# A change to a kernel

A Trainium2 kernel in raw Bass. Each change is traced through the code before it is run; then its result is given, and at the end why.

## The inputs

From the reference program:

~~~python
kernel_name = 'mk_hybrid_d1_jaxref_r8_df8f7e'
~~~

The reference program's inputs, by name, type and shape:

~~~text
L0_attn_a_hidden_state: float32 [4, 512, 128]
L0_attn_a_Wq: float32 [128, 32]
L0_attn_a_bq: float32 [32]
L0_attn_a_Wk: float32 [128, 32]
L0_attn_a_bk: float32 [32]
L0_attn_a_Wv: float32 [128, 32]
L0_attn_a_bv: float32 [32]
L0_attn_a_Wg: float32 [128, 32]
L0_attn_a_bg: float32 [32]
L0_attn_a_Wo: float32 [32, 128]
L0_attn_a_bo: float32 [128]
L0_attn_b_in_proj_w: float32 [128, 512]
L0_attn_b_conv_w: float32 [256, 4]
L0_attn_b_conv_b: float32 [256]
L0_attn_b_x_proj_w: float32 [256, 40]
L0_attn_b_dt_proj_w: float32 [8, 256]
L0_attn_b_dt_proj_b: float32 [256]
L0_attn_b_A_log: float32 [256, 16]
L0_attn_b_D_skip: float32 [256]
L0_attn_b_out_proj_w: float32 [256, 128]
L0_ffn_Wqkv: float32 [6, 128, 3072]
L0_ffn_q_scale: float32 [6, 64]
L0_ffn_k_scale: float32 [6, 64]
L0_ffn_Wo: float32 [6, 1024, 128]
L0_ffn_ln_g: float32 [6, 128]
L0_ffn_ln_b: float32 [6, 128]
L0_ffn_W1: float32 [6, 128, 682]
L0_ffn_b1: float32 [6, 682]
L0_ffn_W2: float32 [6, 341, 128]
L0_ffn_b2: float32 [6, 128]
~~~

## The kernel

This version passes the check below. Parts that the changes do not touch are left out, as marked.

~~~python
import numpy as np
import concourse.bass as bass
from concourse import mybir
from contextlib import ExitStack
F32 = mybir.dt.float32
F32R = mybir.dt.float32r
BF16 = mybir.dt.bfloat16
I32 = mybir.dt.int32
ALU = mybir.AluOpType
ACT = mybir.ActivationFunctionType
AX = mybir.AxisListType
P = 128
B, T, D = 4, 512, 128
EPS = 1e-5
DEPTH, HEADS, DH, WIN = 6, 16, 64, 32
INNER = HEADS * DH
HP = HEADS // 2
# ... lines 18 to 20 left out
TILES = T // P
WPT = P // WIN
# ... lines 23 to 26 left out
WQ = 3 * INNER // 4
# ... lines 28 to 31 left out
MASKED = -1e30
# ... lines 33 to 40 left out
def cnt(it, per_unit, j, k=0):
    return it * (TILES * per_unit) + (per_unit * j + k)
def wait(eng, sem, value):
    if isinstance(value, int) and value <= 0:
        return
    eng.wait_ge(sem, value)
def build(nc, a):
    ctx = ExitStack()
    with ctx:
# ... lines 50 to 55 left out
        ident = sb("ident", [P, P])
# ... lines 57 to 61 left out
        rsq_3kk = sb("rsq_3kk", [P, 2 * HEADS])
        CONSTS = ((ident, "ident"), (center, "center"), (mean, "mean"), (onehot, "onehot"), (maskrow, "maskrow"))
# ... lines 64 to 72 left out
        psum = ctx.enter_context(nc.psum_tensor("psum", [P, 8, CH], F32))
        proj_ps = [psum[:, 0, :], psum[:, 1, :]]
        tr_ps = [psum[:, 2, :], psum[:, 3, :]]
        s_ps = [psum[:, 4, :], psum[:, 5, :]]
        o_ps = [psum[:, 6, :], psum[:, 7, :]]
# ... lines 78 to 87 left out
        wqkv_hi = sb("wqkv_hi", [P, 2, 3 * INNER], F32R)
        wqkv_lo = sb("wqkv_lo", [P, 2, 3 * INNER], F32R)
        wqkv_staged = sb("wqkv_staged", [P, 1, WQ])
        fctx = ctx.enter_context(ExitStack())
        def fsb(name, shape, dt=F32):
            return fctx.enter_context(nc.sbuf_tensor(name, shape, dt))
        def ffn_buffers():
            m = {}
            m["wh"], m["wl"], m["wst"] = wqkv_hi, wqkv_lo, wqkv_staged
            m["wo"] = fsb("wo", [P, HP, D])
            m["w1"] = fsb("w1", [P, 2 * DI])
            m["w2"] = fsb("w2", [P, 3, D])
            m["vec"] = fsb("layer_vectors", [P, NVEC])
            m["rot"] = fsb("rot_base", [P, TILES, 4 * DH])
            m["rots"] = fsb("rot_scaled", [P, TILES, 4 * DH])
            m["qks"] = fsb("qk_scale", [P, 4 * DH])
# ... lines 104 to 107 left out
            m["qk"] = fsb("qk_rows", [P, 2, 2 * INNER])
            m["ss"] = fsb("sumsq", [P, 2 * HEADS])
            m["ny"] = fsb("newton_y", [P, 2 * HEADS])
            m["nt"] = fsb("newton_t", [P, 2 * HEADS])
            m["hs"] = fsb("minus_sumsq", [P, 2 * HEADS])
            m["rn"] = fsb("rnorm", [P, 2, 2 * HEADS])
            m["v"] = fsb("v_rows", [P, 2, 2, HP * DH])
            m["vp"] = fsb("v_pairs", [P, 2, WPT, HP * DH])
            m["qt"] = fsb("q_t", [P, HP, P])
            m["kt"] = fsb("k_t", [P, HP, WIN + T])
            m["mx"] = fsb("minus_row_max", [P, 2, HP])
            m["p"] = fsb("probs", [P, HP, 2, 2 * WIN])
# ... lines 120 to 126 stand in the diff
            return m
        m = ffn_buffers()
        fctx.close()
        def gla_buffers():
# ... lines 131 to 133 left out
            gb["wo"] = fsb("gla_wo", [P, B, D])
# ... lines 135 to 150 left out
        def mamba_buffers():
# ... lines 152 to 159 left out
            mb["wout"] = fsb("mb_out_w", [P, 2, D])
# ... lines 161 to 167 left out
            mb["hi"] = fsb("mb_hi", [3 * XPW, T], BF16)
# ... lines 169 to 188 left out
        gs = {n: sem("g_" + n) for n in (
            "in", "zero", "proj_mm", "proj_ev", "spread_sel", "gather_sel", "vb_mm", "kv", "st", "sq", "sum_mm", "o_ev",
            "out_mm")}
        ms = {n: sem("m_" + n) for n in (
            "in", "zero", "a1", "a2", "in_mm", "x_ev", "z_ev", "conv", "u_ev", "xd_mm", "xd_ev", "split", "dt_mm",
            "dt_ev", "abs", "exp", "poly", "du", "da", "b_mm", "c_mm", "bu", "h", "c_ev", "hc", "y_mm", "yo",
# ... lines 195 to 203 stand in the diff
        vp_sem = [S["vp0"], S["vp1"]]
        def pe_proj(it, u, c):
            layer = (it + u // TILES) // B
            if c == 0:
                nc.tensor.wait_ge(S["xs_lo"], cnt(it, 1, u, 1))
                nc.tensor.wait_ge(S["wconv"], layer * B + B)
            if c < 2:
                wait(nc.tensor, S["v_ev"], cnt(it, 2, u, c - 1))
            else:
                wait(nc.tensor, S["sq_done"], cnt(it, QKC, u, c - 1))
                wait(nc.tensor, S["m_done"], cnt(it, QKC, u, c - 1))
            cols = slice(c * CH, (c + 1) * CH)
            xh, xl = m["xh"][:, u % 2, :], m["xl"][:, u % 2, :]
            wh, wl = m["wh"][:, layer % 2, cols], m["wl"][:, layer % 2, cols]
# ... lines 218 to 236 stand in the diff
                if g >= 2:
                    nc.tensor.wait_ge(S["qkT_ev"], cnt(it, 4, u, g - 1))
                elif after:
                    nc.tensor.wait_ge(S["pT_ev"], cnt(it, 2, u - 2, g + 1))
                for i in range(4):
                    last = nc.tensor.transpose(tr_ps[g % 2][:, i * P:(i + 1) * P],
# ... lines 243 to 256 stand in the diff
                                               m["p"][:, hp, :, :].rearrange("p a k -> p (a k)"),
                                               ident[:, :])
                last.then_inc(S["pT_mm"], 1)
        def pe_scores(it, u, half):
            t = u % TILES
            if half == 0:
                nc.tensor.wait_ge(S["qkT_ev"], cnt(it, 4, u, 4))
                for g in range(2):
                    wait(nc.tensor, S["exp1_done" if g else "sub_done"], cnt(it, 1, u))
                    nc.tensor.matmul(s_ps[g], onehot[64 * g:64 * g + 64, 1 if t == 0 else 0, :],
                                     maskrow[64 * g:64 * g + 64, :], start=True, stop=False,
                                     skip_group_check=True)
            for hp in range(4 * half, 4 * half + 4):
                for par in range(2):
                    rows = slice(64 * par, 64 * par + 64)
                    for w in range(WPT):
                        last = nc.tensor.matmul(
                            s_ps[par][WIN * w:WIN * w + WIN, 64 * hp:64 * hp + 64],
                            m["qt"][rows, hp, WIN * w:WIN * w + WIN],
                            m["kt"][rows, hp, t * P + WIN * w:t * P + WIN * w + 2 * WIN],
                            start=False, stop=True, skip_group_check=True)
# ... lines 278 to 328 stand in the diff
            if j > 0:
                nc.tensor.wait_ge(S["h_done"], 2 * e + j)
                nc.tensor.wait_ge(S["gelu_done"], 3 * e + j)
            at, n = DT_TILES[j]
            nc.tensor.matmul(o_ps[1][:n, :], m["w1"][:, DI + at:DI + at + n], m["xn"][:, :], start=True, stop=True)
# ... lines 334 to 340 stand in the diff
                last = nc.tensor.matmul(o_ps[0], m["w2"][:n, j, :], m["h"][:n, j, :], start=(j == 0), stop=(j == 2))
            last.then_inc(S["d5_mm"], 1)
        def pe_pv_banks(e, u):
            if u == 0:
                nc.tensor.wait_ge(S["d1_ev"], e + 1)
            elif u == 1:
                nc.tensor.wait_ge(S["xc_ev"], 2 * (e + 1))
                nc.tensor.wait_ge(S["std_done"], e + 1)
            elif u == 2:
# ... lines 350 to 352 left out
        def pe_body(it, mlp, ahead):
            for u in range(TILES):
                o_free = cnt(it, 2, u)
                proj, nxt, prev = ahead or u + 2 < TILES, ahead or u + 1 < TILES, mlp or u > 0
                if nxt:
                    pe_qk_t(it, u + 1, prev, (0, 1))
                if proj:
                    pe_proj(it, u + 2, 1)
                if mlp and u == 1:
                    pe_center(it - 1, o_free)
                if mlp and u == 3:
                    pe_up(it - 1, 1, o_free)
                if nxt:
                    pe_qk_t(it, u + 1, prev, (2, 3))
                if mlp and u == 2:
# ... lines 368 to 375 stand in the diff
                    pe_proj(it, u + 2, 3)
                if mlp and u == 0:
                    pe_wo(it - 1, 0)
                if mlp and u == 1:
# ... lines 380 to 386 stand in the diff
                    pe_proj(it, u + 2, 4)
                if mlp and u == 0:
                    pe_wo(it - 1, 1)
                if mlp and u == 3:
                    pe_down(it - 1, o_free)
                if nxt:
# ... lines 393 to 400 left out
        def pe_ffn(first):
# ... lines 402 to 409 left out
            pe_body(first, False, True)
            if first == 0:
                pe_body(1, True, True)
# ... lines 413 to 419 stand in the diff
            pe_var(last, 0)
            nc.tensor.wait_ge(S["std_done"], last + 1)
            pe_rstd(last, 0)
# ... lines 423 to 425 left out
        def act_square(it, u, c):
            nc.scalar.wait_ge(S["qkv_mm"], cnt(it, NCH, u, c + 1))
            wait(nc.scalar, S["red_done"], cnt(it, QKC, u, c - 1))
            nc.scalar.activation(m["sq"][:, c % 2, :], proj_ps[c % 2], ACT.Square).then_inc(S["sq_done"], 1)
        def act_v(it, u, c):
            nc.scalar.wait_ge(S["qkv_mm"], cnt(it, NCH, u, QKC + c + 1))
            if c == 0:
# ... lines 433 to 448 stand in the diff
            for g in groups:
                nc.scalar.wait_ge(S["qkT_mm"], cnt(it, 4, u, g + 1))
                hp = 4 * (g % 2)
                out = (m["qt"][:, hp:hp + 4, :] if g < 2
                       else m["kt"][:, hp:hp + 4, WIN + t * P:WIN + (t + 1) * P])
                nc.scalar.activation(out, tr_ps[g % 2].rearrange("p (i q) -> p i q", i=4), ACT.Copy)\
                    .then_inc(S["qkT_ev"], 1)
# ... lines 456 to 476 stand in the diff
            wait(nc.scalar, S["xn1"], e)
            nc.scalar.activation(ln_xc[:, :], o_ps[0], ACT.Copy).then_inc(S["xc_ev"], 1)
            wait(nc.scalar, S["d3_mm"], e)
            nc.scalar.activation(ln_sq[:, :], o_ps[0], ACT.Square).then_inc(S["xc_ev"], 1)
        def act_std(e):
            nc.scalar.wait_ge(S["d3_mm"], e + 1)
            wait(nc.scalar, S["rstd_done"], e)
            nc.scalar.activation(ln_col_std[:, :], o_ps[1][:, 0:TILES], ACT.Sqrt, bias=eps_t[:, :])\
                .then_inc(S["std_done"], 1)
        def act_gelu(e, j):
            n = DT_TILES[j][1]
            nc.scalar.wait_ge(S["d4_mm"], 3 * e + j + 1)
            if j == 0:
                nc.scalar.wait_ge(S["vec_in"], (e + 1) * 16)
# ... lines 491 to 494 left out
            nc.scalar.activation(m["gl"][:n, j % 2, :], o_ps[1][:n, :], ACT.Gelu,
                                 bias=m["vec"][:n, 5 + j:6 + j]).then_inc(S["gelu_done"], 1)
        def act_body(it, mlp, ahead):
            for u in range(TILES):
                proj, nxt, prev = ahead or u + 2 < TILES, ahead or u + 1 < TILES, mlp or u > 0
                if nxt:
# ... lines 501 to 505 left out
                if nxt:
                    act_qk_t(it, u + 1, (2, 3))
                if mlp and u == 1:
# ... lines 509 to 516 stand in the diff
                    act_std(it - 1)
                if mlp and u == 2:
                    act_gelu(it - 1, 0)
                if mlp and u == 3:
# ... lines 521 to 525 left out
                    act_v(it, u + 2, 1)
                if nxt:
                    act_exp_odd(it, u + 1)
                if ahead or u + 3 < TILES:
# ... lines 530 to 535 stand in the diff
                for c in range(QKC):
                    act_square(first, u, c)
                for c in range(2):
                    act_v(first, u, c)
# ... lines 540 to 542 left out
            act_exp_even(first, 0)
            act_body(first, False, True)
            if first == 0:
                act_body(1, True, True)
# ... lines 547 to 553 stand in the diff
                act_gelu(last, j)
        V = nc.vector
        def dve_xs(it, u):
            t, b = u % TILES, (it + u // TILES) % B
# ... lines 558 to 560 left out
            V.tensor_scalar(m["xh"][:, u % 2, :], src, 1.0, None, ALU.mult).then_inc(S["xs_hi"], 1)
# ... lines 562 to 564 left out
        def dve_tables(layer, half):
            V.wait_ge(S["qks_in"], (layer + 1) * 16)
            tiles = slice(2 * half, 2 * half + 2)
            wait(V, S["m_done"], (layer * B - 1) * (TILES * QKC) + (2 * half + 2) * QKC)
            V.tensor_tensor(m["rots"][:, tiles, :], m["rot"][:, tiles, :],
                            m["qks"][:, :].unsqueeze(1).to_broadcast([P, 2, 4 * DH]), ALU.mult)\
                .then_inc(S["rots_done"], 1)
        def dve_rotate(layer, j, u, chunks):
            it, t = layer * B + j, u % TILES
            if t % 2 == 0 and chunks[0] == 0:
                V.wait_ge(S["rots_done"], 2 * layer + (2 * ((j + u // TILES) // B) + t // 2 + 1))
            for c in chunks:
                o = 2 * DH * (c // 2)
                ps = proj_ps[c % 2].rearrange("p (h e) -> p h e", e=DH).unsqueeze(1).to_broadcast([P, 2, HC, DH])
                cos_sin = m["rots"][:, t, o:o + 2 * DH].rearrange("p (a e) -> p a e", a=2).unsqueeze(2)\
                    .to_broadcast([P, 2, HC, DH])
                V.wait_ge(S["sq_done"], cnt(it, QKC, u, c + 1))
                wait(V, S["add_done"], cnt(it, QKC, u, c - 1))
                V.tensor_tensor(m["mm"][:, c % 2, :, :].rearrange("p a (h e) -> p a h e", e=DH), ps, cos_sin, ALU.mult)\
                    .then_inc(S["m_done"], 1)
                V.tensor_reduce(m["ss"][:, HC * c:HC * c + HC],
                                m["sq"][:, c % 2, :].rearrange("p (h e) -> p h e", e=DH), AX.X, ALU.add)\
                    .then_inc(S["red_done"], 1)
        SEED, STEPS = 6, 4
        def dve_rnorm(it, u):
            n = [0]
            def link(ins):
                n[0] += 1
                ins.then_inc(S["seed"], 1)
                if n[0] < SEED:
                    V.wait_ge(S["seed"], cnt(it, SEED, u, n[0]))
            ss, hs, y, t_ = m["ss"][:, :], m["hs"][:, :], m["ny"][:, :], m["nt"][:, :]
            V.wait_ge(S["red_done"], cnt(it, QKC, u, QKC))
            wait(V, S["newton"], cnt(it, STEPS, u))
            link(V.tensor_scalar(hs, ss, 1e-24, -RSQ_C, ALU.max, ALU.mult))
            link(V.tensor_scalar(y.bitcast(I32), hs.bitcast(I32), -0.5, float(MAGIC - 2 ** 30), ALU.mult, ALU.add))
            link(V.tensor_tensor(t_, y, y, ALU.mult))
            link(V.tensor_tensor(ss, t_, hs, ALU.mult))
            link(V.scalar_tensor_tensor(t_, ss, 10.0 / 3.0, ss, ALU.add, ALU.mult))
            link(V.scalar_tensor_tensor(y, t_, 5.0, y, ALU.add, ALU.mult))
        def dve_softmax_in(it, u):
            V.wait_ge(S["s_mm"], cnt(it, 2, u, 2))
            wait(V, S["exp1_done"], cnt(it, 1, u))
            V.tensor_reduce(m["mx"][:, :, :], psum[:, 4:6, :].rearrange("p g (h k) -> p g h k", k=2 * WIN), AX.X, ALU.max,
                            negate=True).then_inc(S["max_done"], 1)
# ... lines 610 to 634 stand in the diff
            V.wait_ge(S["d1_mm"], e + 1)
            for rows, x in stream(e % B):
                last_ = V.tensor_tensor(x, o_ps[0][rows, :], x, ALU.add)
            last_.then_inc(S["d1_ev"], 1)
        def dve_rstd(e):
# ... lines 640 to 644 left out
            V.scalar_tensor_tensor(ln_diag, ident[:, :].unsqueeze(1).to_broadcast([P, TILES, P]), float(P),
                                   ln_col_rstd[:, :].unsqueeze(2).to_broadcast([P, TILES, P]), ALU.mult, ALU.mult)\
                .then_inc(S["diag_done"], 1)
        def dve_norm(e):
            V.wait_ge(S["vec_in"], (e + 1) * 16)
            V.wait_ge(S["d6_mm"], e + 1)
            wait(V, S["d4_mm"], 3 * e)
            V.scalar_tensor_tensor(m["xn"][:, :], ln_xc[:, :], m["vec"][:, 0:1], o_ps[1], ALU.mult, ALU.mult)\
                .then_inc(S["xn1"], 1)
            V.wait_ge(S["xn1"], e + 1)
            V.tensor_scalar(m["xn"][:, :], m["xn"][:, :], m["vec"][:, 1:2], None, ALU.add).then_inc(S["xn2"], 1)
        def dve_hidden(e, j):
# ... lines 657 to 659 left out
            V.scalar_tensor_tensor(m["h"][:n, j, :], o_ps[0][:n, :], m["vec"][:n, 2 + j:3 + j], m["gl"][:n, j % 2, :],
                                   ALU.add, ALU.mult).then_inc(S["hidden_done" if j == 2 else "h_done"], 1)
        def dve_down(e):
            V.wait_ge(S["d5_mm"], e + 1)
            V.wait_ge(S["d1_ev"], e + 1)
            for rows, x in stream(e % B):
                last_ = V.scalar_tensor_tensor(x, o_ps[0][rows, :], m["vec"][rows, 8:9], x, ALU.add, ALU.add)
            last_.then_inc(S["stream"], 1)
        def dve_body(layer, j, mlp, ahead, more):
            it = layer * B + j
            for u in range(TILES):
                proj, nxt = ahead or u + 2 < TILES, ahead or u + 1 < TILES
# ... lines 672 to 697 left out
                    dve_wo(it - 1)
                if u == 3 and ahead and j == B - 1:
                    dve_tables(layer + 1, 1)
                if nxt:
# ... lines 702 to 708 stand in the diff
            V.wait_ge(S["wstaged"], (k + 1) * 16)
            hi = m["wh"][:, par, bass.ds(at, WQ)]
            V.tensor_scalar(hi, m["wst"][:, 0, :], 1.0, None, ALU.mult).then_inc(S["whi_done"], 1)
            V.wait_ge(S["whi_done"], k + 1)
            V.tensor_tensor(m["wl"][:, par, bass.ds(at, WQ)], m["wst"][:, 0, :], hi.bitcast(F32), ALU.subtract)\
                .then_inc(S["wconv"], 1)
        def dve_ffn(first):
# ... lines 716 to 728 left out
            with nc.vector.Fori(layer + 1, layer + DEPTH - 1) as l:
                for j in range(B):
                    dve_body(l, j, True, True, True)
            for j in range(B):
                dve_body(layer + DEPTH - 1, j, True, j < B - 1, j < B - 1 or first == 0)
# ... lines 734 to 739 left out
        G = nc.gpsimd
        def pool_newton(it, u):
            n = [0]
            def link(ins):
                n[0] += 1
                ins.then_inc(S["newton"], 1)
                G.wait_ge(S["newton"], cnt(it, STEPS, u, n[0]))
            y, t_ = m["ny"][:, :], m["nt"][:, :]
            G.wait_ge(S["seed"], cnt(it, SEED, u, SEED))
            wait(G, S["rot_done"], cnt(it, QKC, u - 1))
            link(G.tensor_tensor(t_, y, y, ALU.mult))
# ... lines 751 to 757 stand in the diff
                G.wait_ge(S["m_done"], cnt(it, QKC, u, c + 1))
                half = "p (h a e) -> p h a e"
                cos = m["mm"][:, c % 2, 0, :].rearrange(half, a=2, e=DH // 2)
# ... lines 761 to 766 stand in the diff
                part = qk[:, c * CH:(c + 1) * CH].rearrange("p (h e) -> p h e", e=DH)
                G.tensor_tensor(part, part, m["rn"][:, u % 2, HC * c:HC * c + HC].unsqueeze(2)
                                .to_broadcast([P, HC, DH]), ALU.mult).then_inc(S["rot_done"], 1)
        def pool_ffn(first):
            last = first + PHASE - 1
            G.wait_ge(zeroed, 3)
            for u in range(2):
# ... lines 774 to 782 stand in the diff
            SP.wait_ge(S["v_ev"], cnt(it, 2, u, 2))
            wait(SP, S["o_mm"], (it * TILES + (u - 1)) * 2)
            for par in range(2):
                for half in range(2):
                    for w in range(WPT):
                        slot, src_w = u % 2, w if half else w - 1
                        if src_w < 0:
                            slot, src_w = ((u - 1) % 2, WPT - 1) if t else (slot, 0)
                        at = 64 * par + 32 * half
                        SP.dma_start(m["vp"][at:at + WIN, u % 2, w, :],
                                     m["v"][WIN * src_w:WIN * src_w + WIN, slot, par, :])\
                            .then_inc(vp_sem[u % 2], 16)
        def sp_weights(k):
            wait(SP, S["wconv"], k)
            SP.dma_start(m["wst"][:, 0, :], a["Wqkv"][(k // 4) % DEPTH, :, bass.ds((k % 4) * WQ, WQ)])\
                .then_inc(S["wstaged"], 16)
        def sp_scales(layer):
            wait(SP, S["rots_done"], 2 * layer)
            SP.dma_start(m["qks"][:, :], a["qk_scale"][layer % DEPTH, :, :].to_broadcast([P, 4 * DH]))\
                .then_inc(S["qks_in"], 16)
        def sp_wo(e):
            wait(SP, S["d1_mm"], e)
            SP.dma_start(m["wo"][:, :, :], a["Wo"][(e // B) % DEPTH, :, :].rearrange("(h p) n -> p h n", p=P))\
                .then_inc(S["wo_in"], 16)
        def sp_w1(e):
            wait(SP, S["d4_mm"], 3 * e)
            SP.dma_start(m["w1"][:, :], a["W1"][(e // B) % DEPTH, :, :]).then_inc(S["w1_in"], 16)
        def sp_w2(e):
            l = (e // B) % DEPTH
            wait(SP, S["d5_mm"], e)
            SP.dma_start(m["w2"][:, 0:2, :], a["W2"][l, 0:2 * P, :].rearrange("(j p) n -> p j n", p=P))\
                .then_inc(S["w2_in"], 16)
            SP.dma_start(m["w2"][0:DI - 2 * P, 2, :], a["W2"][l, 2 * P:DI, :]).then_inc(S["w2_in"], 16)
            SP.wait_ge(S["stream"], B + e)
            SP.dma_start(m["vec"][:, :], a["vectors"][l, :, :]).then_inc(S["vec_in"], 16)
        def sp_ffn(first):
# ... lines 819 to 843 left out
            with nc.sync.Fori(layer + 1, layer + DEPTH - 1) as l:
                for j in range(B):
                    body(l, j, True, True, True, True)
            for j in range(B):
                body(layer + DEPTH - 1, j, True, j < B - 1, j < B - 1 or first == 0, False)
# ... lines 849 to 864 left out
        def act_ln(stage):
            n = stage * B
            for b in range(B):
# ... lines 868 to 872 left out
                else:
                    nc.scalar.activation(xf[:, b, 1:1 + T], psum[:, b, :], ACT.Copy).then_inc(lnx_ev, 1)
# ... lines 875 to 881 left out
        def dve_ln(stage):
# ... lines 883 to 892 left out
            for b in range(B):
# ... lines 894 to 898 left out
                V.scalar_tensor_tensor(gelu[:, b % 2, :].rearrange("p (t q) -> p t q", t=TILES),
                                       ident[:, :].unsqueeze(1).to_broadcast([P, TILES, P]), float(P),
                                       ln_cols[:, 1, b, :].unsqueeze(2).to_broadcast([P, TILES, P]),
                                       ALU.mult, ALU.mult).then_inc(ln_diag_done, 1)
# ... lines 903 to 914 left out
        def pe_gla():
# ... lines 916 to 947 left out
            nc.tensor.matmul(s_ps[0], gb["zero"][:, :], gb["v"][:, :], start=False, stop=True).then_inc(gs["sum_mm"], 1)
            nc.tensor.wait_ge(gs["o_ev"], 1)
# ... lines 950 to 954 left out
        def act_gla():
# ... lines 956 to 961 left out
            def select(v, r, first=False):
                if not first:
                    nc.scalar.wait_ge(gs["vb_mm"], v - (RING - 1))
                nc.scalar.activation(gb["spread"][:, r, :, :],
                                     ident[:, :].rearrange("p (b v) -> p b v", v=GK)[:, :, bass.ds(v, 1)]
                                     .to_broadcast([P, B, GK]), ACT.Copy).then_inc(gs["spread_sel"], 1)
# ... lines 968 to 978 left out
            nc.scalar.activation(gb["o"][:, :], s_ps[0], ACT.Copy).then_inc(gs["o_ev"], 1)
        def dve_gla():
            V.memset(gb["zero"][:, :], 0.0).then_inc(gs["zero"], 1)
            V.wait_ge(gs["proj_ev"], 4)
            def one(v, r, first=False):
# ... lines 984 to 986 left out
                V.tensor_tensor(gb["kv"][:, r, :], proj_ps[r % 2], gb["k"][:, :], ALU.mult).then_inc(gs["kv"], 1)
# ... lines 988 to 1001 left out
        def pool_gla():
            G.wait_ge(gs["proj_ev"], 4)
            def one(v, r, first=False):
                G.wait_ge(gs["st"], v + 1)
                if not first:
                    G.wait_ge(gs["sum_mm"], v - (RING - 1))
                G.tensor_tensor(gb["sq"][:, r, :], gb["st"][:, r, :], gb["q"][:, :], ALU.mult).then_inc(gs["sq"], 1)
# ... lines 1009 to 1073 left out
        def act_mamba():
            A_ = nc.scalar
            A_.wait_ge(ms["in"], len(MB_IN) * 16)
            A_.activation(mb["a"][:, :, :], mb["alog"][:, :, :], ACT.Exp).then_inc(ms["a1"], 1)
            def batch(b, first):
# ... lines 1079 to 1081 left out
                A_.activation(mb["xp"][:, :, SHIFT:], psum[:, 0:2, :], ACT.Copy).then_inc(ms["x_ev"], 1)
# ... lines 1083 to 1094 left out
                A_.activation(mb["xd"][:, :], psum[0:3 * XPW, 6, :], ACT.Copy).then_inc(ms["xd_ev"], 1)
# ... lines 1096 to 1098 left out
                A_.activation(mb["e"][:, :, :], mb["ab"][:, :, :], ACT.Exp, scale=-1.0).then_inc(ms["exp"], 1)
                A_.wait_ge(ms["poly"], (len(LOG1P) + 2) * b + (len(LOG1P) + 2))
                A_.wait_ge(ms["a2"], 1)
                for n in range(NST):
# ... lines 1103 to 1110 left out
                    A_.activation(mb["c"][:, n % 2, :], psum[:, 2 + n % 2, :], ACT.Copy).then_inc(ms["c_ev"], 1)
# ... lines 1112 to 1114 left out
        def dve_mamba():
# ... lines 1116 to 1118 left out
            V.tensor_scalar(mb["a"][:, :, :], mb["a"][:, :, :], -1.0, None, ALU.mult).then_inc(ms["a2"], 1)
            V.wait_ge(ms["zero"], 1)
            NP_ = len(LOG1P) + 2
            def batch(b, first):
# ... lines 1123 to 1125 left out
                for k in range(CONV):
                    for j in range(2):
                        src, tap = mb["xp"][:, j, k:k + T], mb["conv"][:, j, k:k + 1]
                        if k == 0:
                            V.tensor_scalar(mb["cv"][:, j, :], src, tap, None, ALU.mult).then_inc(ms["conv"], 1)
# ... lines 1131 to 1143 left out
                V.tensor_copy(mb["hi"][:, :], mb["xd"][:, :]).then_inc(ms["split"], 1)
                V.wait_ge(ms["split"], 6 * b + 1)
                V.tensor_tensor(mb["r1"][:, :], mb["xd"][:, :], mb["hi"][:, :], ALU.subtract).then_inc(ms["split"], 1)
# ... lines 1147 to 1155 left out
                V.scalar_tensor_tensor(mb["parts"][:, :], mb["r2"][:, :], part[:, 2:3], mb["pb"][:, :],
                                       ALU.mult, ALU.add).then_inc(ms["split"], 1)
# ... lines 1158 to 1161 left out
                V.tensor_scalar(pl, e, LOG1P[-1], None, ALU.mult).then_inc(ms["poly"], 1)
                for i, c in enumerate(LOG1P[-2::-1]):
                    V.wait_ge(ms["poly"], NP_ * b + (i + 1))
                    V.scalar_tensor_tensor(pl, pl, c, e, ALU.add, ALU.mult).then_inc(ms["poly"], 1)
# ... lines 1166 to 1169 left out
                V.tensor_tensor(mb["du"][:, :, :], mb["dl"][:, :, :], mb["u"][:, :, :], ALU.mult).then_inc(ms["poly"], 1)
                V.wait_ge(ms["poly"], NP_ * b + NP_)
                for n in range(NST):
# ... lines 1173 to 1179 left out
                    for j in range(2):
# ... lines 1181 to 1185 left out
                        V.tensor_tensor_scan(mb["h"][:, n % 2, j, :], mb["da"][:, n % 2, j, :],
                                             mb["bu"][:, n % 2, j, :], 0.0,
                                             ALU.mult, ALU.add).then_inc(ms["h"], 1)
# ... lines 1189 to 1191 left out
                for j in range(2):
                    V.scalar_tensor_tensor(mb["yo"][:, j, :], mb["u"][:, j, :], mb["cols"][:, j, 2:3],
                                           psum[:, 4 + j, :], ALU.mult, ALU.add).then_inc(ms["yo"], 1)
# ... lines 1195 to 1200 left out
                V.tensor_tensor(xm[:, b, :], xm[:, b, :], psum[:, 7, :], ALU.add).then_inc(x_ready, 1)
# ... lines 1202 to 1204 left out
        def pool_mamba():
            def batch(b, first):
                for n in range(NST):
                    G.wait_ge(ms["c_ev"], 16 * b + n + 1)
                    for j in range(2):
                        k = 2 * n + j
                        G.wait_ge(ms["h"], 32 * b + k + 1)
                        if not (first and n < 2):
                            G.wait_ge(ms["y_mm"], 32 * b + k - 3)
# ... lines 1214 to 1266 left out
        def _(act):
# ... lines 1268 to 1276 left out
            for g in range(B):
                act.wait_ge(out_tr, g + 1)
                nc.scalar.activation(xrows[:, 4 * g:4 * g + 4, :], tr_ps[g % 2].rearrange("p (i c) -> p i c", i=4),
                                     ACT.Copy).then_inc(out_ev, 1)
        def dve_ffn_start(n, stage):
            V.memset(m["kt"][:, :, 0:WIN], 0.0).then_inc(zeroed, 1)
# ... lines 1283 to 1286 left out
        def _(dve):
# ... lines 1288 to 1290 left out
            for g in range(B):
                V.wait_ge(x_tr, g + 1)
                V.tensor_copy(xm[:, g, :], tr_ps[g % 2]).then_inc(x_ready, 1)
# ... lines 1294 to 1315 left out
def constants():
    half = np.arange(0, DH, 2, dtype=np.float32)
    inv_freq = (1.0 / np.power(np.float32(10000.0), half / np.float32(DH))).astype(np.float32)
    t = np.arange(T, dtype=np.float32)
    freqs = t[:, None] * inv_freq[None, :]
    base = (half + np.float32(0.4 * DH)) / np.float32(1.4 * DH)
    power = (t - T // 2) / np.float32(WIN // 2)
    scale = np.power(base[None, :], power[:, None]).astype(np.float32)
    cos, sin = np.cos(freqs), np.sin(freqs)
    inv = np.float32(1.0) / scale
    qscale = scale * np.float32(QK_SCALE)
    def two(x, y):
        return np.concatenate([x, y], -1)
    rot = np.concatenate([two(cos * qscale, cos * qscale), two(sin * qscale, -sin * qscale),
                          two(cos * inv, cos * inv), two(sin * inv, -sin * inv)], -1).astype(np.float32)
    rot = rot.reshape(TILES, P, 4 * DH).transpose(1, 0, 2)
    tau = np.arange(WIN)
    prev = np.where(tau[:, None] > tau[None, :], MASKED, 0.0)
    own = np.where(tau[:, None] < tau[None, :], MASKED, 0.0)
    maskrow = np.zeros((64, HC, 2 * WIN), np.float32)
    maskrow[:WIN] = np.concatenate([prev, own], 1)[:, None, :]
    maskrow[WIN, :, :WIN] = MASKED
    onehot = np.zeros((64, 2, P), np.float32)
    onehot[:WIN] = np.tile(np.eye(WIN), (1, WPT))[:, None, :]
    onehot[WIN, 1, :WIN] = 1.0
    bf = mybir.dt.np(BF16)
    pick = np.zeros((P, 4 * (2 * GK - 1)), np.float32)
    pick[np.arange(P), 4 * (GK - 1) + np.arange(P) // GK] = 1.0
    bc = np.zeros((3 * XPW, 2 * NST, P), np.float32)
    part = np.zeros((3 * XPW, 3), np.float32)
# ... lines 1346 to 1349 left out
    return {"gla_pick": pick, "mb_part": part, "mb_bc_pick": bc.astype(bf), "rot": np.ascontiguousarray(rot), "maskrow": np.tile(maskrow.reshape(64, CH), (2, 1)).astype(bf),
            "onehot": np.tile(onehot, (2, 1, 1)).astype(bf), "ident": np.eye(P, dtype=np.float32),
            "center": (np.eye(P) - 1.0 / P).astype(np.float32), "mean": np.full((P, P), 1.0 / P, np.float32)}
def layout(inputs):
# ... lines 1354 to 1359 stand in the diff
    vec[:, :, 0] = f["L0_ffn_ln_g"]
    vec[:, :, 1] = f["L0_ffn_ln_b"]
    for j, (at, n) in enumerate(DT_TILES):
# ... lines 1363 to 1366 left out
    def chan(x):
        return x.reshape(2, P, -1).transpose(1, 0, 2)
    g = {n: f["L0_attn_a_" + n] for n in ("Wq", "bq", "Wk", "bk", "Wv", "bv", "Wg", "bg", "Wo", "bo")}
    r["gla_w"] = np.stack([g["Wq"], g["Wk"], g["Wg"], g["Wv"]], 1)
    r["gla_b"] = np.tile(np.stack([g["bq"], g["bk"], g["bg"], g["bv"]], 1), (B, 1))
    wo = np.zeros((GK, B, B, D), np.float32)
    for b in range(B):
        wo[:, b, b, :] = g["Wo"]
    r["gla_wo"] = wo.reshape(P, B, D)
# ... lines 1376 to 1380 left out
    r["mb_cols"] = chan(np.stack([h["conv_b"], h["dt_proj_b"], h["D_skip"]], 1))
    r["mb_x_w"] = chan(np.concatenate([h["x_proj_w"]] * 3, 1))
# ... lines 1383 to 1385 left out
    return {k: np.ascontiguousarray(v) for k, v in (r | constants()).items()}
def kernel(**inputs):
    import numpy as np
# ... lines 1389 to 1395 left out
    tensors["out"] = nc.dram_tensor("out_x", (B, T, D), F32, kind="ExternalOutput").ap()
# ... lines 1397 to 1399 left out
~~~

## The check

Each version is built for the chip and then run in the instruction-level simulator with its race detector on. The run must end, and the outputs must be finite and agree with the reference within bounds. A version can fail by a data race, a semaphore race, a deadlock, NaN or inf, wrong values, a read of memory that it has not written, or a refusal by the build. The simulator fills memory that was never written with NaN and refuses most reads of bytes that still belong to an earlier tile. The race detector takes semaphore waits and drains, with what follows from them, as order. Queue order serves between TensorE's matmuls and transposes, except in the row-tile case below; on another engine it does not order a compute instruction's write after an earlier compute instruction's read, whatever the distance. It also counts as data races, when nothing orders them, two engines on one PSUM bank and 32-partition quadrant, reads included; two matmuls from different row tiles of one tiling mode into one bank and quadrant; and two Pool instructions in which different Q7 cores both read or both write the same 16 partitions, the cores being counted from each operand's start partition. A wait on an engine's compute instruction covers its earlier compute instructions. Most reads of SBUF or PSUM bytes last written under another tensor's name are refused, padding included.

## Change 1, to the kernel above

~~~diff
--- before.py
+++ after.py
@@ -120,7 +120,6 @@
             m["pt"] = fsb("probs_t", [P, HP, P])
             m["den"] = fsb("den", [P, 2, HP])
             m["rden"] = fsb("rden", [P, 2, 2, HP])
-            m["o"] = fsb("o_rows", [P, HP, 2, DH])
             m["ot"] = fsb("o_t", [P, HP, T])
             m["xn"] = fsb("xn_mlp", [P, T])
             m["gl"], m["h"] = gelu, hidden
@@ -195,9 +194,9 @@
             "out_mm", "added")}
         S = {n: sem(n) for n in (
             "xs_hi", "xs_lo", "wstaged", "whi_done", "wconv", "qkv_mm", "sq_done", "m_done", "red_done",
-            "seed", "newton", "add_done", "rot_done", "v_ev", "vp0", "vp1", "oT_mm", "oT_ev", "qkT_mm",
+            "seed", "newton", "add_done", "rot_done", "v_ev", "vp0", "vp1", "pn_done", "oT_ev", "qkT_mm",
             "qkT_ev", "s_mm", "max_done", "sub_done", "den_sum", "exp1_done", "exp0_done", "den_done", "pT_mm", "pT_ev",
-            "o_mm", "o_ev", "wo_in", "w1_in", "w2_in", "vec_in", "qks_in", "rots_done", "d1_mm", "d1_ev",
+            "o_mm", "wo_in", "w1_in", "w2_in", "vec_in", "qks_in", "rots_done", "d1_mm", "d1_ev",
             "d2_mm", "xc_ev", "d3_mm", "std_done", "rstd_done", "diag_done", "d6_mm", "xn1", "xn2", "d4_mm",
             "gelu_done", "h_done", "hidden_done", "d5_mm", "stream")}
         ln_done = [sem("ln0_done"), S["stream"], sem("ln2_done"), sem("ln3_done")]
@@ -218,19 +217,6 @@
             nc.tensor.matmul(proj_ps[c % 2], xh, wh, start=True, stop=False)
             nc.tensor.matmul(proj_ps[c % 2], xh, wl, start=False, stop=False)
             nc.tensor.matmul(proj_ps[c % 2], xl, wh, start=False, stop=True).then_inc(S["qkv_mm"], 1)
-        def pe_out_t(it, u, qk_after):
-            for g in range(2):
-                nc.tensor.wait_ge(S["o_ev"], cnt(it, 2, u, 2))
-                if qk_after:
-                    nc.tensor.wait_ge(S["qkT_ev"], cnt(it, 4, u + 2, g + 3))
-                else:
-                    nc.tensor.wait_ge(S["pT_ev"], cnt(it, 2, u, g + 1))
-                for i in range(4):
-                    hp = 4 * g + i
-                    last = nc.tensor.transpose(tr_ps[g][:, i * P:(i + 1) * P],
-                                               m["o"][:, hp, :, :].rearrange("p a e -> p (a e)"),
-                                               ident[:, :])
-                last.then_inc(S["oT_mm"], 1)
         def pe_qk_t(it, u, after, groups):
             for g in groups:
                 nc.tensor.wait_ge(S["rot_done"], cnt(it, QKC, u, g + 1))
@@ -243,14 +229,13 @@
                                                m["qk"][:, u % 2, (4 * g + i) * P:(4 * g + i + 1) * P],
                                                ident[:, :])
                 last.then_inc(S["qkT_mm"], 1)
-        def pe_probs_t(it, u, qk_after, out_before):
+        def pe_probs_t(it, u, qk_after):
             for g in range(2):
-                nc.tensor.wait_ge(S["exp0_done"], cnt(it, 1, u, 1))
-                nc.tensor.wait_ge(S["exp1_done"], cnt(it, 1, u, 1))
-                if out_before:
-                    nc.tensor.wait_ge(S["oT_ev"], cnt(it, 2, u - 1, g + 1))
-                elif qk_after:
+                nc.tensor.wait_ge(S["pn_done"], cnt(it, 2, u, 2))
+                if qk_after:
                     nc.tensor.wait_ge(S["qkT_ev"], cnt(it, 4, u + 1, g + 3))
+                else:
+                    wait(nc.tensor, S["pT_ev"], cnt(it, 2, u - 1, g + 1))
                 for i in range(4):
                     hp = 4 * g + i
                     last = nc.tensor.transpose(tr_ps[g][:, i * P:(i + 1) * P],
@@ -278,51 +263,53 @@
                     if hp == HP - 1:
                         last.then_inc(S["s_mm"], 1)
         def pe_pv(it, u, half):
-            for hp in range(4 * half, 4 * half + 4):
-                for par in range(2):
-                    rows = slice(64 * par, 64 * par + 64)
-                    for w in range(WPT):
-                        last = nc.tensor.matmul(
-                            o_ps[par][WIN * w:WIN * w + WIN, 64 * hp:64 * hp + 64],
-                            m["pt"][rows, hp, WIN * w:WIN * w + WIN],
-                            m["vp"][rows, u % 2, w, DH * hp:DH * hp + DH],
-                            start=True, stop=True)
-                    if hp == HP - 1:
-                        last.then_inc(S["o_mm"], 1)
+            for i in range(0, 4, 2):
+                for w in range(WPT):
+                    for hi in (i, i + 1):
+                        for side in range(2):
+                            bank = side ^ half
+                            hp, par = 4 * bank + hi, side ^ (hi & 1)
+                            rows = slice(64 * side, 64 * side + 64)
+                            last = nc.tensor.matmul(
+                                o_ps[bank][64 * par:64 * par + 64, P * hi + WIN * w:P * hi + WIN * w + WIN],
+                                m["vp"][rows, u % 2, w, DH * hp:DH * hp + DH],
+                                m["pt"][rows, hp, WIN * w:WIN * w + WIN],
+                                start=True, stop=True)
+                            if half == 1 and hi == 3 and w == WPT - 1:
+                                last.then_inc(S["o_mm"], 1)
         def pe_pv_ready(it, u, mlp):
             nc.tensor.wait_ge(vp_sem[u % 2], it * 512 + 256 * (u // 2 + 1))
             nc.tensor.wait_ge(S["pT_ev"], cnt(it, 2, u, 2))
-            wait(nc.tensor, S["o_ev"], cnt(it, 2, u))
+            wait(nc.tensor, S["oT_ev"], cnt(it, 2, u))
             if mlp:
                 pe_pv_banks(it - 1, u)
         def pe_wo(e, half):
             if half == 0:
                 nc.tensor.wait_ge(S["wo_in"], (e + 1) * 16)
                 nc.tensor.wait_ge(S["oT_ev"], (e + 1) * 8)
-                nc.tensor.wait_ge(S["o_ev"], (e + 1) * 8 - 1)
             for hp in range(4 * half, 4 * half + 4):
                 last = nc.tensor.matmul(o_ps[0], m["wo"][:, hp, :], m["ot"][:, hp, :],
                                         start=(hp == 0), stop=(hp == HP - 1))
             if half == 1:
                 last.then_inc(S["d1_mm"], 1)
         def pe_center(e, o_free):
-            wait(nc.tensor, S["o_ev"], o_free)
+            wait(nc.tensor, S["oT_ev"], o_free)
             nc.tensor.wait_ge(S["d1_ev"], e + 1)
             nc.tensor.matmul(o_ps[0], center[:, :], xf[:, e % B, 0:T], start=True, stop=True).then_inc(S["d2_mm"], 1)
         def pe_var(e, o_free):
-            wait(nc.tensor, S["o_ev"], o_free)
+            wait(nc.tensor, S["oT_ev"], o_free)
             nc.tensor.wait_ge(S["xc_ev"], 2 * (e + 1))
             for t in range(TILES):
                 last = nc.tensor.matmul(o_ps[1][:, t:t + 1], ln_sq[:, t * P:(t + 1) * P], mean[:, 0:1],
                                         start=True, stop=True)
             last.then_inc(S["d3_mm"], 1)
         def pe_rstd(e, o_free):
-            wait(nc.tensor, S["o_ev"], o_free)
+            wait(nc.tensor, S["oT_ev"], o_free)
             nc.tensor.wait_ge(S["diag_done"], e + 1)
             nc.tensor.matmul(o_ps[1], mean[:, :], ln_rstd[:, :], start=True, stop=True).then_inc(S["d6_mm"], 1)
         def pe_up(e, j, o_free):
             if j < 2:
-                wait(nc.tensor, S["o_ev"], o_free)
+                wait(nc.tensor, S["oT_ev"], o_free)
             if j == 0:
                 nc.tensor.wait_ge(S["w1_in"], (e + 1) * 16)
                 nc.tensor.wait_ge(S["xn2"], e + 1)
@@ -334,7 +321,7 @@
             nc.tensor.matmul(o_ps[0][:n, :], m["w1"][:, at:at + n], m["xn"][:, :],
                              start=True, stop=True).then_inc(S["d4_mm"], 1)
         def pe_down(e, o_free):
-            wait(nc.tensor, S["o_ev"], o_free)
+            wait(nc.tensor, S["oT_ev"], o_free)
             nc.tensor.wait_ge(S["w2_in"], (e + 1) * 32)
             nc.tensor.wait_ge(S["hidden_done"], e + 1)
             for j, (_, n) in enumerate(DT_TILES):
@@ -368,8 +355,6 @@
                     pe_rstd(it - 1, o_free)
                 if proj:
                     pe_proj(it, u + 2, 2)
-                if prev:
-                    pe_out_t(it, u - 1, nxt)
                 if mlp and u == 3:
                     pe_up(it - 1, 2, o_free)
                 if proj:
@@ -380,7 +365,7 @@
                     pe_var(it - 1, o_free)
                 if mlp and u == 2:
                     pe_up(it - 1, 0, o_free)
-                pe_probs_t(it, u, nxt, prev)
+                pe_probs_t(it, u, nxt)
                 if nxt:
                     pe_scores(it, u + 1, 0)
                 if proj:
@@ -413,7 +398,6 @@
             with nc.tensor.Fori(max(first + 1, 2), last) as it:
                 pe_body(it, True, True)
             pe_body(last, True, False)
-            pe_out_t(last, 3, False)
             pe_wo(last, 0)
             pe_wo(last, 1)
             pe_center(last, 0)
@@ -433,16 +417,16 @@
                 wait(nc.scalar, vp_sem[u % 2], it * 512 + 256 * (u // 2))
                 wait(nc.scalar, vp_sem[(u + 1) % 2], it * 512 + 256 * ((u - 1) // 2 + 1))
             nc.scalar.activation(
-                m["v"][:, u % 2, :, 256 * c:256 * c + 256].rearrange("p a (i e) -> p i a e", e=DH),
-                proj_ps[c % 2].rearrange("p (i a e) -> p i a e", a=2, e=DH), ACT.Copy).then_inc(S["v_ev"], 1)
+                m["v"][:, u % 2, :, 256 * c:256 * c + 256],
+                proj_ps[c % 2].rearrange("p (s n) -> p s n", s=2), ACT.Copy).then_inc(S["v_ev"], 1)
         def act_out_t(it, u):
             t = u % TILES
+            nc.scalar.wait_ge(S["o_mm"], cnt(it, 2, u, 2))
+            if t == 0:
+                wait(nc.scalar, S["d1_mm"], it + u // TILES)
             for g in range(2):
-                nc.scalar.wait_ge(S["oT_mm"], cnt(it, 2, u, g + 1))
-                if t == 0:
-                    wait(nc.scalar, S["d1_mm"], it + u // TILES)
                 nc.scalar.activation(m["ot"][:, 4 * g:4 * g + 4, t * P:(t + 1) * P],
-                                     tr_ps[g].rearrange("p (i q) -> p i q", i=4), ACT.Copy).then_inc(S["oT_ev"], 1)
+                                     o_ps[g].rearrange("p (i q) -> p i q", i=4), ACT.Copy).then_inc(S["oT_ev"], 1)
         def act_qk_t(it, u, groups):
             t = u % TILES
             wait(nc.scalar, S["s_mm"], cnt(it, 2, u))
@@ -456,21 +440,27 @@
         def act_probs_t(it, u):
             for g in range(2):
                 nc.scalar.wait_ge(S["pT_mm"], cnt(it, 2, u, g + 1))
-                wait(nc.scalar, S["o_mm"], cnt(it, 2, u - 1, g + 1))
+                wait(nc.scalar, S["o_mm"], cnt(it, 2, u - 1, 2))
                 nc.scalar.activation(m["pt"][:, 4 * g:4 * g + 4, :], tr_ps[g].rearrange("p (i q) -> p i q", i=4),
                                      ACT.Copy).then_inc(S["pT_ev"], 1)
+        def probs(par):
+            p = m["p"][:, :, :, :].rearrange("p (i j) s k -> p i (j s) k", j=2)
+            return p[:, :, 1:3, :] if par else p[:, :, 0:4:3, :]
+        def pairs(row):
+            return row.rearrange("p (i j) -> p i j", j=2).unsqueeze(3).to_broadcast([P, HP // 2, 2, 2 * WIN])
         def act_exp_odd(it, u):
             nc.scalar.wait_ge(S["max_done"], cnt(it, 1, u, 1))
             wait(nc.scalar, S["pT_mm"], cnt(it, 2, u))
             wait(nc.scalar, S["den_done"], cnt(it, 1, u))
             for hp in range(HP):
-                last = nc.scalar.activation(m["p"][:, hp, 1, :], s_ps[1][:, 2 * WIN * hp:2 * WIN * (hp + 1)], ACT.Exp,
+                last = nc.scalar.activation(m["p"][:, hp, 1 - hp % 2, :], s_ps[1][:, 2 * WIN * hp:2 * WIN * (hp + 1)], ACT.Exp,
                                             bias=m["mx"][:, 1, hp:hp + 1],
                                             accum_out=m["den"][:, 1, hp:hp + 1])
             last.then_inc(S["exp1_done"], 1)
         def act_exp_even(it, u):
             nc.scalar.wait_ge(S["sub_done"], cnt(it, 1, u, 1))
-            nc.scalar.activation(m["p"][:, :, 0, :], m["p"][:, :, 0, :], ACT.Exp)\
+            even = probs(0)
+            nc.scalar.activation(even, even, ACT.Exp)\
                 .then_inc(S["exp0_done"], 1)
         def act_center(e):
             nc.scalar.wait_ge(S["d2_mm"], e + 1)
@@ -509,8 +499,6 @@
                     act_center(it - 1)
                 if proj:
                     act_square(it, u + 2, 2)
-                if prev:
-                    act_out_t(it, u - 1)
                 if proj:
                     act_square(it, u + 2, 3)
                 if mlp and u == 1:
@@ -530,6 +518,7 @@
                     act_square(it, u + 3, 0)
                 if nxt:
                     act_exp_even(it, u + 1)
+                act_out_t(it, u)
         def act_ffn(first):
             last = first + PHASE - 1
             for u in range(2):
@@ -547,7 +536,6 @@
             with nc.scalar.Fori(max(first + 1, 2), last) as it:
                 act_body(it, True, True)
             act_body(last, True, False)
-            act_out_t(last, 3)
             act_center(last)
             act_std(last)
             for j in range(3):
@@ -610,25 +598,17 @@
             V.wait_ge(S["max_done"], cnt(it, 1, u, 1))
             wait(V, S["pT_mm"], cnt(it, 2, u))
             wait(V, S["den_sum"], cnt(it, 1, u))
-            V.tensor_tensor(m["p"][:, :, 0, :], s_ps[0].rearrange("p (h k) -> p h k", k=2 * WIN),
-                            m["mx"][:, 0, :].unsqueeze(2).to_broadcast([P, HP, 2 * WIN]), ALU.add)\
+            V.tensor_tensor(probs(0), s_ps[0].rearrange("p (i j k) -> p i j k", j=2, k=2 * WIN), pairs(m["mx"][:, 0, :]),
+                            ALU.add)\
                 .then_inc(S["sub_done"], 1)
         def dve_den(it, u):
             V.wait_ge(S["exp0_done"], cnt(it, 1, u, 1))
             wait(V, S["den_done"], cnt(it, 1, u))
-            V.tensor_reduce(m["den"][:, 0, :], m["p"][:, :, 0, :], AX.X, ALU.add).then_inc(S["den_sum"], 1)
+            V.tensor_reduce(m["den"][:, 0, :].rearrange("p (i j) -> p i j", j=2), probs(0), AX.X, ALU.add).then_inc(S["den_sum"], 1)
             V.wait_ge(S["den_sum"], cnt(it, 1, u, 1))
             V.wait_ge(S["exp1_done"], cnt(it, 1, u, 1))
-            wait(V, S["o_ev"], cnt(it, 2, u - 1))
+            wait(V, S["pn_done"], cnt(it, 2, u - 1))
             V.reciprocal(m["rden"][:, u % 2, :, :], m["den"][:, :, :]).then_inc(S["den_done"], 1)
-        def dve_out(it, u):
-            V.wait_ge(S["den_done"], cnt(it, 1, u, 1))
-            for g in range(2):
-                V.wait_ge(S["o_mm"], cnt(it, 2, u, g + 1))
-                wait(V, S["oT_mm"], cnt(it, 2, u))
-                V.tensor_tensor(m["o"][:, :, g, :], o_ps[g].rearrange("p (h e) -> p h e", e=DH),
-                                m["rden"][:, u % 2, g, :].unsqueeze(2).to_broadcast([P, 8, DH]),
-                                ALU.mult).then_inc(S["o_ev"], 1)
         def stream(b):
             return ((slice(0, 64), xf[0:64, b, 0:T]), (slice(64, 128), xf[64:128, b, 1:1 + T]))
         def dve_wo(e):
@@ -702,7 +682,6 @@
                     dve_softmax_in(it, u + 1)
                 if mlp and u == 1:
                     dve_rstd(it - 1)
-                dve_out(it, u)
         def dve_weights(it):
             k = it + B
             par, at = (k // 4) % 2, (k % 4) * WQ
@@ -751,7 +730,12 @@
             link(G.tensor_tensor(t_, t_, m["hs"][:, :], ALU.mult))
             link(G.tensor_tensor(t_, t_, rsq_3kk[:, :], ALU.add))
             link(G.tensor_tensor(m["rn"][:, u % 2, :], y, t_, ALU.mult))
-        def pool_rotate(it, u):
+        def pool_probs(it, u):
+            G.wait_ge(S["den_done"], cnt(it, 1, u, 1))
+            for par in range(2):
+                p = probs(par)
+                G.tensor_tensor(p, p, pairs(m["rden"][:, u % 2, par, :]), ALU.mult).then_inc(S["pn_done"], 1)
+        def pool_rotate(it, u, norm=False):
             qk = m["qk"][:, u % 2, :]
             wait(G, S["qkT_mm"], cnt(it, 4, u - 1))
             for c in range(QKC):
@@ -761,6 +745,8 @@
                 sin = m["mm"][:, c % 2, 1, :].rearrange(half, a=2, e=DH // 2)
                 G.tensor_tensor(qk[:, c * CH:(c + 1) * CH].rearrange(half, a=2, e=DH // 2), cos, sin[:, :, ::-1, :], ALU.add)\
                     .then_inc(S["add_done"], 1)
+                if norm and c == 1:
+                    pool_probs(it, u - 2)
             pool_newton(it, u)
             for c in range(QKC):
                 G.wait_ge(S["add_done"], cnt(it, QKC, u, c + 1))
@@ -774,9 +760,11 @@
                 pool_rotate(first, u)
             with nc.gpsimd.Fori(first, last) as it:
                 for u in range(TILES):
-                    pool_rotate(it, u + 2)
+                    pool_rotate(it, u + 2, True)
             for u in range(2):
-                pool_rotate(last, u + 2)
+                pool_rotate(last, u + 2, True)
+            for u in range(2, TILES):
+                pool_probs(last, u)
         SP = nc.sync
         def sp_pairs(it, u):
             t = u % TILES
@@ -1354,6 +1342,9 @@
     f = {k: np.asarray(v) for k, v in inputs.items()}
     r = {"x": f["L0_attn_a_hidden_state"], "Wqkv": f["L0_ffn_Wqkv"], "Wo": f["L0_ffn_Wo"], "W1": f["L0_ffn_W1"],
          "W2": f["L0_ffn_W2"]}
+    side = [2 * (4 * c + i) + (s ^ (i & 1)) for c in range(2) for s in range(2) for i in range(4)]
+    v_cols = np.concatenate([np.arange(2 * INNER)] + [2 * INNER + DH * h + np.arange(DH) for h in side])
+    r["Wqkv"] = r["Wqkv"][:, :, v_cols]
     qs, ks = f["L0_ffn_q_scale"], f["L0_ffn_k_scale"]
     r["qk_scale"] = np.concatenate([qs, qs, ks, ks], -1)[:, None, :]
     vec = np.zeros((DEPTH, P, NVEC), np.float32)
~~~

### Trace

1. Hunks, in the diff's order.
- `m["o"]` (o_rows) is dropped. `oT_mm` and `o_ev` go, and `pn_done` comes in.
- `pe_out_t` is removed.
- `pe_probs_t` now waits on `pn_done`, then on `qkT_ev` or `pT_ev`.
- `pe_pv` writes the transposed product: 64 partitions by 32 columns, bank `side ^ half`, partitions `64 * par`. `o_mm` rises only in half 1.
- The `o_ev` waits in pe_pv_ready, pe_center, pe_var, pe_rstd, pe_up and pe_down become `oT_ev`; pe_wo drops its wait.
- `act_v` writes v side-major. `act_out_t` reads `o_ps` and moves to the end of each `act_body` trip.
- `probs` is a new view of `m["p"]`, used by the even exp, subtract, reduce and the Pool product; `pairs` splits and broadcasts the row passed to it.
- `dve_out` is removed, and the reciprocal waits on `pn_done`.
- `pool_probs` is new, inside `pool_rotate` after c=1, with two tail calls.
- `layout` permutes the V columns of Wqkv.

2. Head layout. `act_exp_odd` writes slot `1 - hp % 2`, so odd heads sit in slot 1 for even hp and slot 0 for odd hp. In `probs(1)`, `1:3` selects (j0,s1),(j1,s0); `0:4:3` selects (j0,s0),(j1,s1). The merge `(j s)` has steps 128 and 64, so it is regular. In `pe_pv`, `par = side ^ (hi & 1)` agrees. For V, `side` lists c, then s, then i, with head `2*(4c+i) + (s ^ (i & 1))`. Chunk c therefore lands as [s][i·64], and `vp` column `DH*hp` on rows `64*side` is the same head. Output rows `64*par` with column block hi of bank `hp//4` match `wo` viewed as `(h p)`. The values agree.

3. Normalisation. `rden[:, u%2, par, :]` is indexed by hp, and `pairs` splits it in order. The weights are normalised over keys before transposition, which matches the old division. Operands are `[P,4,2,64]` in SBUF, so Pool touches no PSUM.

4. Orders around `m["p"]`. `pool_probs` waits `den_done` cnt(it,1,u,1). DVE has by then waited on exp1_done and den_sum, and the reciprocal is later on DVE than the reduce, so the Pool write follows every earlier read and write. PE waits `pn_done` for both increments. The next writers, `act_exp_odd` and the subtract, wait `pT_mm`. `rden` slot u%2: the reciprocal for u waits `pn_done` cnt(it,2,u-1), i.e. both products through u-2, the last user of that slot. Closed.

5. Transpose banks. With `nxt`, qk_t(u+1) takes tr_ps after `pT_ev` of u-1, and probs_t(u) waits `qkT_ev` g+3 of u+1. At u=3 of the last trip no qk_t intervenes, and the wait is `pT_ev` of u=2. With out_t gone nothing else holds these banks. `pt` reuse: `act_probs_t` waits both `o_mm` increments of u-1. Closed.

6. Can Pool block PE? At trip u, Pool does adds c=0,1 of u+2, then waits `den_done(u)`. DVE's rotate c=2,3 need add_done only up to c=1, which is issued before `pool_probs`. PE issues proj c=1,2,3 ahead of `pe_probs_t`. The place of `dve_den` in `dve_body` is in lines left out; the printed waits show no cycle. The tail covers u=0,1 inside rotate and u=2,3 separately, so `pn_done` reaches eight per trip.

7. `o_ps` reuse against other engines. `act_out_t` waits both `o_mm`; pe_pv(u+1) waits `oT_ev` cnt(it,2,u+1) in its own numbering, which covers both copies. pe_wo waits `(e+1)*8`, so both banks are free. DVE's reads of `o_ps[0]` precede pv through `pe_pv_banks`, partly left out. `ot` at t=0 waits `d1_mm`. sp_pairs counts two `o_mm` per u, and half 1 gives exactly two, from side 0 and side 1 at hi=3, w=3. Closed.

8. Row tiles in `pe_pv`. The stationary and moving rows are `64*side`, so side is the row tile. The old code had rows `64*par` and bank `o_ps[par]`: one row tile per bank throughout. Now:
- half 0: side 0 → bank 0, side 1 → bank 1.
- half 1: side 0 → bank 1, side 1 → bank 0.
Within one half each bank sees one row tile. Across halves the question is quadrants. Half 0's final matmul is i=2, w=3, hi=3, side=1: bank 1, hp=7, par = 1^1 = 0, partitions 0–63. Half 1's first is hi=0, side=0: bank 1, hp=4, par=0, partitions 0–63. Same bank, same quadrants, different row tiles, both with K=64 and M=64, hence one tiling mode. Disjoint columns (480–511 against 0–31) do not help: the Trainium skill's PSUM page says colliding is by bank and quadrant, and that software must order row tiles.

9. What could stand between the halves? `pe_pv` contains no wait, and the `o_mm` increment is in half 1 only, so no semaphore can show half 0's completion. `pe_pv_ready` waits on events that precede half 0. The calls themselves are in lines 393 to 400, left out. Between them there may be a full-row projection, c=5 under `proj` or c=0 of u+3, which may separate the halves on most trips. At `pe_body(last, True, False)` with u=3, `ahead` is False, so `proj` and `nxt` are both False and any such guarded projection is absent. The MLP pieces for u=3 are all printed earlier. Unless something unconditional sits there, the halves abut.

10. Could queue order serve? The tensor engine page says matmuls complete in program order, yet the PSUM page measures two writes from different row tiles into one bank × quadrant raising the collision, and the check excepts row tiles from queue order. The pair in step 8 stays unordered, and the mirrored pair in bank 0 (half 0 side 0, half 1 side 1) likewise.

11. Weighing. Layout, counts and Pool ordering close. One fault remains: the swap `bank = side ^ half` hands each bank from one row tile to the other with no wait. The forecast is a data race between PE matmuls in the `o_ps` banks, with the residual doubt resting on the left-out calls between halves.

Verdict before the run: it fails with a data race (chance of passing: 36 in 100).

### Result

The version failed with a data race.

~~~text
PsumBankConflict: PSUM bank conflict (core 0): PE WRITE(psum) and the earlier PE WRITE(psum) both use PSUM bank 7, partitions 0-31, and nothing orders them: the earlier instruction is PE instruction #408 and engine PE is only synchronized with PE instructions through #341. PSUM collision: two Tensor Engine matmuls from different row tiles (stationary operands at SBUF partitions 64 and 0, tiling mode 64x64) write the same PSUM bank quadrant (partitions 0-63 and 0-63) without ordering. The PE array runs different row tiles of one tiling mode concurrently; on trn2 this is NRT error 1004 (PSUM_COLLISION) at 4 or more fp32 columns per matmul and silently wrong sums at 1-2 columns.
Prior Instruction I-3152 :  PE Matmult out=[dt.float32@psum_set+4064:[[4096, 64], [1, 32]]] in=[dt.float32@probs_t_set+66528:[[1024, 64], [1, 32]], dt.float32@v_pairs_set+264128:[[4096, 64], [1, 64]]] start_tensor_calc=True stop_tensor_calc=True tile_size=(64, 64) tile_position=(64, 0) 
Current Instruction I-3159 :  PE Matmult out=[dt.float32@psum_set+3584:[[4096, 64], [1, 32]]] in=[dt.float32@probs_t_set+512:[[1024, 64], [1, 32]], dt.float32@v_pairs_set+256:[[4096, 64], [1, 64]]] start_tensor_calc=True stop_tensor_calc=True tile_size=(64, 64) tile_position=(0, 0) 
~~~

## Trying a fix

Trace steps 8 to 10 found this. The prior write, start partition 64, offset 4064, is half 0's last matmul in bank 7; the current one, start partition 0, offset 3584, is half 1's first. PE's self-synchronization reaches only #341, not #408, so a completion wait is missing.

~~~diff
--- before.py
+++ after.py
@@ -197,5 +197,5 @@
             "seed", "newton", "add_done", "rot_done", "v_ev", "vp0", "vp1", "pn_done", "oT_ev", "qkT_mm",
             "qkT_ev", "s_mm", "max_done", "sub_done", "den_sum", "exp1_done", "exp0_done", "den_done", "pT_mm", "pT_ev",
-            "o_mm", "wo_in", "w1_in", "w2_in", "vec_in", "qks_in", "rots_done", "d1_mm", "d1_ev",
+            "o_mm", "pv_half", "wo_in", "w1_in", "w2_in", "vec_in", "qks_in", "rots_done", "d1_mm", "d1_ev",
             "d2_mm", "xc_ev", "d3_mm", "std_done", "rstd_done", "diag_done", "d6_mm", "xn1", "xn2", "d4_mm",
             "gelu_done", "h_done", "hidden_done", "d5_mm", "stream")}
@@ -264,4 +264,6 @@
                         last.then_inc(S["s_mm"], 1)
         def pe_pv(it, u, half):
+            if half == 1:
+                nc.tensor.wait_ge(S["pv_half"], cnt(it, 2, u, 2))
             for i in range(0, 4, 2):
                 for w in range(WPT):
@@ -276,6 +278,6 @@
                                 m["pt"][rows, hp, WIN * w:WIN * w + WIN],
                                 start=True, stop=True)
-                            if half == 1 and hi == 3 and w == WPT - 1:
-                                last.then_inc(S["o_mm"], 1)
+                            if hi == 3 and w == WPT - 1:
+                                last.then_inc(S["o_mm" if half else "pv_half"], 1)
         def pe_pv_ready(it, u, mlp):
             nc.tensor.wait_ge(vp_sem[u % 2], it * 512 + 256 * (u // 2 + 1))
~~~

Half 0 raises `pv_half` on the last matmul of each side, and half 1 waits for both, so neither bank passes to the other row tile early. The next half 0 already waits `oT_ev`, which follows both `o_mm` increments. `o_mm` stays at two per tile. The change freed two semaphores and used one, so the total returns to the old one. The remaining risk is a second fault, hidden so far, in the Pool product or in the left-out call order. Chance of passing: 77 in 100.

The patched version passed the check.

The run confirms that ordering half 1 after both sides of half 0 cures the reported race, with Pool normalisation and the transposed product kept; the patched version was not run on a chip. The wait is needed for both banks, since each changes row tile. That the next half 0 "already waits `oT_ev`" rests on `pe_pv_ready` being called there, in lines left out.

## Why change 1 failed

The deciding rule, in the message and the Trainium skill's PSUM page, is that matmuls from different row tiles of one tiling mode into one bank and quadrant need ordering; disjoint columns do not help.

The first kernel was protected by pairing `o_ps[par]` with rows `64 * par`, so each bank kept one row tile through both halves.

A chip can be harmed where two such matmuls are in flight together: the page measures error 1004 at 4 or more fp32 columns, and these matmuls have 32. What the chip would have in flight between the halves depends in part on calls in lines left out.

The trace in hindsight. Step 8 decided it: it names the pair reported.

Step 9 is false in "so no semaphore can show half 0's completion": a wait on a later PE increment, such as a projection's `qkv_mm`, would cover half 0 as well. The message shows that no such order existed for this pair.

Step 9 also rested on the left-out calls and chose u=3 of the last trip. The reported `v_pairs` offsets (1984 and 256 within the row) lie in slot 0, so u is even there; the failing run did not report the u=3 case. Step 10's mirrored bank 0 pair was not reported either; the patched version orders both.

To carry over. When a change to row-tiled matmuls remaps PSUM outputs, list for each bank and quadrant the operand start partitions that write it, across successive calls as well as inside one; two different row tiles of one tiling mode there need an order that a semaphore wait or a drain gives, directly or through what follows from it; queue order does not serve.
